# A change to a kernel

A Trainium2 kernel in Tile for eight cores. Each change is traced through the code before it is run; then its result is given, and at the end why.

## The inputs

From the reference program:

~~~python
kernel_name = 'mk_prb_d1_jaxref_r8_58298f'
_drawn_inputs = setup_float32
def setup_float32(seed: int=0):
    np.random.seed(seed)
    _w = jnp.asarray
    def _L0_attn_setup():
        import jax, jax.numpy as jnp
        import numpy as np
        N_HEAD = 16
        key = jax.random.key(0)
        k1, k2, k3, k4, k5 = jax.random.split(key, 5)
        B, T, C = (8, 256, 128)
        hs = C // N_HEAD
        return {'ids': jax.random.normal(k1, (B, T, C), dtype=jnp.float32), 'qkv_w': jax.random.normal(k2, (3 * hs, C), dtype=jnp.float32) * C ** (-0.5), 'qkv_b': jax.random.normal(k3, (3 * hs,), dtype=jnp.float32) * 0.02, 'proj_w': jax.random.normal(k4, (C, C), dtype=jnp.float32) * C ** (-0.5), 'proj_b': jax.random.normal(k5, (C,), dtype=jnp.float32) * 0.02}
    _L0_attn_in = _L0_attn_setup()
    def _L0_ffn_setup():
        import jax, jax.numpy as jnp
        import numpy as np
        B, T, D, FF, E, TOP_K = (4, 256, 128, 512, 8, 2)
        key = jax.random.key(0)
        k0, k1, k2, k3 = jax.random.split(key, 4)
        x = jax.random.normal(k0, (B, T, D), dtype=jnp.float32)
        router_w = jax.random.normal(k1, (E, D), dtype=jnp.float32) * D ** (-0.5)
        w1 = jax.random.normal(k2, (E, D, FF), dtype=jnp.float32) * D ** (-0.5)
        w2 = jax.random.normal(k3, (E, FF, D), dtype=jnp.float32) * FF ** (-0.5)
        return {'x': x, 'router_w': router_w, 'w1': w1, 'w2': w2}
    _L0_ffn_in = _L0_ffn_setup()
    _d = {'L0_attn_ids': _L0_attn_in['ids'], 'L0_attn_qkv_w': _L0_attn_in['qkv_w'], 'L0_attn_qkv_b': _L0_attn_in['qkv_b'], 'L0_attn_proj_w': _L0_attn_in['proj_w'], 'L0_attn_proj_b': _L0_attn_in['proj_b'], 'L0_ffn_router_w': _L0_ffn_in['router_w'], 'L0_ffn_w1': _L0_ffn_in['w1'], 'L0_ffn_w2': _L0_ffn_in['w2']}
    _x0 = _d['L0_attn_ids']
    _d['L0_attn_ids'] = jax.random.normal(jax.random.fold_in(jax.random.key(0), 1), (16, 256, 128), dtype=_x0.dtype)
    del _x0
    return _d
def setup_float32(seed=0):
    import zlib
    import numpy as np
    out = dict(_drawn_inputs(seed))
    spreads = {}
    factors = {'L0_attn_proj_b': 198.065,
     'L0_ffn_router_w': 8.0,
     'L0_ffn_w1': 7.826,
     'L0_ffn_w2': 7.146,
     'L0_attn_qkv_b': 2.726}
    for name, (base, spread) in spreads.items():
        noise = np.random.default_rng([zlib.crc32(name.encode()), seed]).standard_normal(out[name].shape)
        drawn = base * np.exp(spread * noise) if base else spread * noise
        out[name] = jnp.asarray(drawn.astype(out[name].dtype))
    for name, factor in factors.items():
        out[name] = (out[name] * factor).astype(out[name].dtype)
    return out
def setup_inputs():
    return {k: jnp.asarray(v).astype(jnp.bfloat16) for k, v in setup_float32(0).items()}
~~~

## The kernel

This version passes the check below.

~~~python
import numpy as np
import ml_dtypes
import concourse.bass as bass
from concourse import mybir
BF = mybir.dt.bfloat16
F32 = mybir.dt.float32
ALU = mybir.AluOpType
ACTF = mybir.ActivationFunctionType
AX = mybir.AxisListType
ET = mybir.EngineType
def input_shard_spec():
    return {"L0_attn_ids": (None, ("core_a", "core_b", "hbm"), None)}
def _consts():
    P = 128
    i = np.arange(P)
    b = np.arange(16)
    c1 = np.zeros((P, 288))
    c1[:, 0:128] = np.eye(P)
    c2 = c1[:, 128:]
    c2[:, 0:16] = (i % 16)[:, None] < b[None, :]
    c2[:, 16:32] = (i % 16)[:, None] == b[None, :]
    c2[:, 32:48] = (i // 8)[:, None] == b[None, :]
    c2[:, 48:52] = (i // 32)[:, None] == np.arange(4)[None, :]
    c2[:, 64:128] = np.broadcast_to((1024.0 * np.arange(8))[:, None], (8, 8)).reshape(64)
    def blk(n):
        return i[:, None] // n == i[None, :] // n
    cb = np.concatenate([
        blk(32) & (i[:, None] <= i[None, :]),
        blk(8) & (i[:, None] < i[None, :]),
        i[:, None] >= i[None, :],
        np.broadcast_to(np.arange(1, 65), (P, 64)),
    ], axis=1)
    perm = np.zeros((P, 2, 2, P), np.float32)
    for h in range(2):
        for u in range(2):
            perm[:, h, u, :] = 2 * i[:, None] + u - 128 * h == i[None, :]
    c3 = np.zeros((8, P, 9), np.float32)
    for pid in range(8):
        c3[pid, :, 0] = i // 16 < pid
        c3[pid, :, 1:9] = np.arange(8) < pid
    return (c1.astype(ml_dtypes.bfloat16), cb.astype(ml_dtypes.bfloat16), c3,
            perm.reshape(P, 512).astype(ml_dtypes.bfloat16))
def kernel(tc, ins, outs):
    nc = tc.nc
    x, out = ins["L0_attn_ids"], outs[0]
    qkv_w, qkv_b = ins["L0_attn_qkv_w"], ins["L0_attn_qkv_b"]
    proj_w, proj_b = ins["L0_attn_proj_w"], ins["L0_attn_proj_b"]
    rw, w1, w2 = ins["L0_ffn_router_w"], ins["L0_ffn_w1"], ins["L0_ffn_w2"]
    c1_np, cb_np, c3_np, perm_np = _consts()
    perm_d = nc.inline_tensor(perm_np, name="perm_d")
    cb_d = nc.inline_tensor(cb_np, name="cb_d")
    c1_d = nc.inline_tensor(c1_np, name="c1_d")
    c3_d = nc.inline_tensor(c3_np, name="c3_d")
    with (
        tc.sbuf_pool(name="sb", bufs=1) as sb,
        tc.sbuf_pool(name="hp", bufs=6) as hp,
        tc.psum_pool(name="pu", bufs=2) as pu,
        tc.psum_pool(name="py", bufs=2) as py,
        tc.psum_pool(name="ps", bufs=1) as ps,
        tc.psum_pool(name="pm", bufs=1) as pm,
        tc.manual_schedule(engines={ET.PE, ET.Activation, ET.DVE, ET.SP, ET.Pool}),
    ):
        xs = sb.tile([128, 4, 128], BF, name="xs")
        c12 = sb.tile([128, 288], BF, name="c12")
        ident, c2 = c12[:, 0:128], c12[:, 128:288]
        cb = sb.tile([128, 448], BF, name="cb")
        perm = sb.tile([128, 2, 2, 128], BF, name="perm")
        xsd = sb.tile([128, 2, 128], BF, name="xsd")
        c3 = sb.tile([128, 9], F32, name="c3")
        wsm = sb.tile([8, 4, 128], BF, name="wsm")
        pw = sb.tile([128, 128], BF, name="pw")
        w8a = sb.tile([128, 128], BF, name="w8a")
        nc.gpsimd.memset(w8a[:], 0.0)
        qb = sb.tile([1, 24], BF, name="qb")
        w1s = sb.tile([128, 8, 512], BF, name="w1s")
        w2s = sb.tile([128, 8, 512], BF, name="w2s")
        call = sb.tile([128, 8], BF, name="call")
        sall = sb.tile([128, 8, 8], F32, name="sall")
        every = [sb.tile([64, 16, 128], BF, name=f"every{t}") for t in range(2)]
        every.append(sb.tile([128, 8, 256], BF, name="every2"))
        nc.sync.dma_start(out=xs[:].rearrange("p t c -> p (t c)"),
                          in_=x[:, :, :].rearrange("b (q t) c -> (b q) (t c)", t=4))
        nc.sync.dma_start(out=c12[:], in_=c1_d[:, :])
        pid = nc.scalar.partition_id()
        nc.scalar.dma_start(out=c3[:], in_=c3_d[bass.ds(pid, 1), :, :].rearrange("o p f -> p (o f)"))
        nc.sync.dma_start(out=wsm[:, 3, :], in_=rw[:, :])
        nc.sync.dma_start(out=wsm[:, 0:3, :], in_=qkv_w[:, :].rearrange("(g r) c -> r g c", g=3))
        def load_w1(e):
            nc.sync.dma_start(out=w1s[:, e, :], in_=w1[e, :, :])
        def load_w2(e):
            nc.sync.dma_start(out=w2s[:, e, :], in_=w2[e, :, :].rearrange("(p k) d -> p (k d)", k=4))
        load_w1(0)
        load_w1(1)
        load_w2(0)
        nc.sync.dma_start(out=qb[:], in_=qkv_b[None, :])
        load_w2(1)
        load_w1(2)
        nc.sync.dma_start(out=cb[:], in_=cb_d[:, :])
        nc.sync.dma_start(out=pw[:], in_=proj_w[:, :])
        load_w1(3)
        load_w2(2)
        nc.sync.dma_start(out=w8a[8:9, :], in_=proj_b[None, :])
        load_w2(3)
        load_w1(4)
        load_w2(4)
        nc.sync.dma_start(out=perm[:].rearrange("p h u m -> p (h u m)"), in_=perm_d[:, :])
        load_w1(5)
        load_w2(5)
        xq = x[:, :, :].rearrange("b (q t) c -> (b q) t c", t=4)
        for h in range(2):
            nc.sync.dma_start(out=xsd[:, h, :], in_=xq[64 * h:64 * h + 64, 0:2, :])
        for e in (6, 7):
            load_w1(e)
            load_w2(e)
        bdi, bd8, low, slot = cb[:, 0:128], cb[:, 128:256], cb[:, 256:384], cb[:, 384:448]
        thr = c2[:, 64:128].rearrange("p (c e) -> p c e", c=8)
        eps = sb.tile([128, 1], F32, name="eps")
        nc.vector.memset(eps[:], 1e-5)
        ones = sb.tile([128, 256], BF, name="ones")
        nc.vector.memset(ones[:], 1.0)
        junk = sb.tile([128, 1], F32, name="junk")
        nc.scalar.activation(junk[:], eps[:], ACTF.Sqrt)
        zz = sb.tile([128, 8], F32, name="zz")
        nc.vector.memset(zz[:], 0.0)
        cx = sb.tile([128, 8], BF, name="cx")
        nc.vector.memset(cx[:], 0.0)
        cum = sb.tile([128, 4, 9], F32, name="cum")
        nc.vector.memset(cum[:], 0.0)
        ohT = sb.tile([128, 512], BF, name="ohT")
        vt = sb.tile([128, 4, 128], BF, name="vt")
        kr = sb.tile([128, 512], BF, name="kr")
        w8b = sb.tile([128, 128], BF, name="w8b")
        spre = sb.tile([128, 128], BF, name="spre")
        warm = pu.tile([128, 256], F32, name="warm", tag="up")
        misc = pm.tile([128, 512], F32, name="misc")
        def warm_up(n, w=256):
            for _ in range(n):
                nc.tensor.matmul(warm[:, 0:w], ones[:, 0:128], ones[:, 0:w], start=True, stop=True)
        warm_up(9)
        cc = tc.collective(replica_groups=[list(range(8))],
                           shared_outs=[call[:], sall[:]] + [t_[:] for t_ in every], sems=6)
        with cc as cc:
            st = sb.tile([128, 4, 6], F32, name="st")
            mv = sb.tile([128, 4, 2], F32, name="mv")
            std = sb.tile([128, 2], F32, name="std")
            ve = sb.tile([128, 2], F32, name="ve")
            mhalf = sb.tile([128, 2], F32, name="mhalf")
            nc.gpsimd.memset(mhalf[:], -0.5)
            for z in (vt[:].rearrange("p t c -> p (t c)"), kr[:], w8b[:], spre[:], ohT[:]):
                nc.gpsimd.memset(z, 0.0)
            nc.gpsimd.memset(ohT[0:9, :], 1.0)
            rstd = sb.tile([128, 4], F32, name="rstd")
            xn = sb.tile([128, 4, 128], BF, name="xn")
            xnT = sb.tile([128, 512], BF, name="xnT")
            xn4 = xnT[:].rearrange("c (p t) -> c t p", t=4)
            xnd = xnT[:].rearrange("c (p t) -> c p t", t=4)[:, :, 0:2]
            xT = sb.tile([128, 512], BF, name="xT")
            wTs = sb.tile([128, 4, 8], BF, name="wTs")
            def stats(ts):
                for t in ts:
                    nc.vector.bn_stats(out=st[:, t, :], in_=xs[:, t, :])
            def aggr(ts):
                for t in ts:
                    nc.vector.bn_aggr(out=mv[:, t, :], in_=st[:, t, :])
            def norm(ts):
                for t in ts:
                    nc.vector.tensor_scalar(xn[:, t, :], xs[:, t, :], mv[:, t, 0:1], rstd[:, t:t + 1],
                                            ALU.subtract, ALU.mult)
            def xn_transpose(b):
                xnT_ps = ps.tile([128, 256], BF, name="xnT_ps", tag="ps")
                for t in range(2):
                    nc.tensor.transpose(xnT_ps[:, t * 128:(t + 1) * 128], xn[:, 2 * b + t, :], ident)
                nc.vector.tensor_copy(xn4[:, 2 * b:2 * b + 2, :], xnT_ps[:].rearrange("c (u p) -> c u p", u=2))
            L16 = sb.tile([128, 16], BF, name="L16")
            nc.gpsimd.tensor_scalar(L16[:], c2[:, 16:32], c3[:, 0:1], None, ALU.mult)
            nc.gpsimd.tensor_tensor(L16[:], L16[:], c2[:, 0:16], ALU.add)
            Ls = sb.tile([128, 16, 8], BF, name="Ls")
            nc.gpsimd.tensor_copy(Ls[:], L16[:, :, None].to_broadcast([128, 16, 8]))
            stats((0, 1))
            aggr((0, 1))
            nc.scalar.activation(std[:], mv[:, 0:2, 1], ACTF.Sqrt, bias=eps[:])
            nc.scalar.activation(junk[:], eps[:], ACTF.Gelu)
            stats((2, 3))
            warm_up(3)
            xT_ps = pu.tile([128, 512], BF, name="xT_ps", tag="up")
            for t in range(4):
                nc.tensor.transpose(xT_ps[:, t * 128:(t + 1) * 128], xs[:, t, :], ident)
            warm_up(1)
            wT_ps = py.tile([128, 4, 8], BF, name="wT_ps", tag="y")
            for g in range(4):
                nc.tensor.transpose(wT_ps[:, g, :], wsm[:, g, :], ident[0:8, 0:8])
            warm_up(1, 128)
            nc.vector.reciprocal(rstd[:, 0:2], std[:])
            aggr((2,))
            norm((0, 1))
            nc.vector.tensor_copy(wTs[:], wT_ps[:])
            nc.vector.tensor_copy(xT[:], xT_ps[:])
            xn_transpose(0)
            aggr((3,))
            nc.vector.tensor_scalar(ve[:], mv[:, 2:4, 1], 1e-5, None, ALU.add)
            nc.gpsimd.tensor_tensor(rstd[:, 2:4], ve[:], mhalf[:], ALU.pow)
            wr = sb.tile([128, 2, 128], BF, name="wr")
            nc.gpsimd.tensor_copy(wr[:].rearrange("o g (b d) -> o g b d", b=16),
                                  wTs[:, 0:2, None, :].to_broadcast([128, 2, 16, 8]))
            units = ([((0, e), (1, e)) for e in range(5)] + [((2, e), (2, e + 1)) for e in (0, 2, 4, 6)] +
                     [((0, 5), (0, 6)), ((0, 7), (1, 5)), ((1, 6), (1, 7))])
            last = len(units) - 1
            ups, hs, ys, bank = {}, {}, {}, {}
            slots = sb.tile([128, 64, 16], BF, name="slots")
            nc.gpsimd.tensor_copy(slots[:], slot[:, :, None].to_broadcast([128, 64, 16]))
            xg = [sb.tile([128, 4, 2, 64], BF, name=f"xg{j}") for j in range(2)]
            S = sb.tile([128, 64, 16], BF, name="S")
            wS = [sb.tile([128, 4, 2, 64], BF, name=f"wS{j}") for j in range(2)]
            PT = sb.tile([128, 8, 128], BF, name="PT")
            yb = [sb.tile([128, 2, 128], BF, name=f"yb{j}") for j in range(4)]
            def up(u):
                ups[u] = pu.tile([128, 1024], F32, name="up", tag="up")
                both = units[u][0][1] == units[u][1][1]
                for j, (t, e) in enumerate(units[u][:1] if both else units[u]):
                    w1v = w1s[:, e, :].rearrange("d (p k) -> d k p", k=4)
                    n = 256 if both else 128
                    if both:
                        rhs = xnd
                    elif t < 2:
                        rhs = xnd[:, 64 * t:64 * t + 64, :]
                    else:
                        rhs = xg[e // 4][:, e % 4, :, :].rearrange("d t s -> d (t s)")
                    for k in range(4):
                        o = (j * 4 + k) * n
                        nc.tensor.matmul(ups[u][:, o:o + n], w1v[:, k, :], rhs, start=True, stop=True)
            def gel(u):
                hs[u] = hp.tile([128, 1024], BF, name="h")
                p = ups.pop(u)
                if u == last:
                    nc.scalar.activation(hs[u][:, 0:512], p[:, 0:512], ACTF.Gelu)
                    nc.scalar.activation(hs[u][:, 512:1024], p[:, 512:1024], ACTF.Gelu)
                else:
                    nc.scalar.activation(hs[u][:], p[:], ACTF.Gelu)
            def down(u):
                if u % 2 == 0 or u > 3:
                    bank[0] = py.tile([128, 2, 2, 128], F32, name="y", tag="y")
                ys[u] = bank[0][:, u % 2, :, :]
                y = [ys[u][:, 0, :], ys[u][:, 1, :]]
                if u == last:
                    y2 = ps.tile([128, 128], F32, name="y2", tag="ps")
                    y[1] = y2[:]
                h = hs.pop(u)
                both = units[u][0][1] == units[u][1][1]
                for j, (t, e) in enumerate(units[u]):
                    for k in range(4):
                        o = k * 256 + j * 128 if both else (j * 4 + k) * 128
                        nc.tensor.matmul(y[j], h[:, o:o + 128], w2s[:, e, k * 128:(k + 1) * 128],
                                         start=(k == 0), stop=(k == 3))
                if units[u][0][0] < 2:
                    ys[u] = y
            acc = sb.tile([128, 2, 128], F32, name="acc")
            res = sb.tile([128, 4, 128], BF, name="res")
            W = sb.tile([128, 2, 8], F32, name="W")
            Wd = sb.tile([128, 2, 8], F32, name="Wd")
            at = sb.tile([128, 4, 128], F32, name="at")
            def accum(u):
                if units[u][0][0] == 2:
                    nc.vector.tensor_copy(yb[units[u][0][1] // 2][:], ys.pop(u))
                    return
                for (t, e), y in zip(units[u], ys.pop(u)):
                    w = Wd[:, t, e:e + 1]
                    if e == 0:
                        nc.vector.tensor_scalar(acc[:, t, :], y, w, None, ALU.mult)
                    else:
                        dst = res if e == 7 else acc
                        nc.vector.scalar_tensor_tensor(dst[:, t, :], y, w, acc[:, t, :], ALU.mult, ALU.add)
            def combine(u):
                for j, (_, e) in enumerate(units[u]):
                    for t in range(2):
                        nc.tensor.matmul(cts[t], PT[64 * t:64 * t + 64, e, :], yb[e // 2][64 * t:64 * t + 64, j, :],
                                         start=(e == 0), stop=(e == 7), skip_group_check=True)
            def send(i, t, b0, b1):
                n = 16 if t < 2 else 8
                src = res[:, t, :] if t < 2 else res[:, 2:4, :].rearrange("p u c -> p (u c)")
                dst = every[t][8 * b0:8 * b1, :, :]
                cc.remote_dma_broadcast_einops(dst, src[n * b0:n * b1, :], remote_sem=cc.sems[i],
                                               repeat="R (b i) f -> S (b R) i f", sizes={"i": n})
                cc.wait_inc(cc.sems[i], 16, acquire=[dst])
                ob = 8 * t if t < 2 else 0
                ov = out[ob + b0:ob + b1, :, :].rearrange("b (r q t) c -> (b r) q t c", r=8, t=4)
                ov = ov[:, :, 0:2, :] if t < 2 else ov[:, :, 2:4, :]
                nc.sync.dma_start(out=ov.rearrange("p q t c -> p q (t c)"),
                                  in_=dst.rearrange("p (q t) c -> p q (t c)", q=8))
            lg_ps = misc[:, 0:40].rearrange("p (t e) -> p t e", t=5)
            nc.tensor.matmul(lg_ps[:, 4, :], ones[:, 0:128], wTs[:, 3, :], start=True, stop=True)
            warm_up(1)
            for t in range(4):
                nc.tensor.matmul(lg_ps[:, t, :], xT[:, t * 128:(t + 1) * 128], wTs[:, 3, :],
                                 start=True, stop=True)
            warm_up(1, 128)
            up(0)
            up(1)
            ssum = sb.tile([128, 8], F32, name="ssum")
            nc.vector.tensor_copy(ssum[:], lg_ps[:, 4, :])
            lg = sb.tile([128, 4, 8], F32, name="lg")
            ms = sb.tile([128, 4, 8], F32, name="ms")
            nc.vector.tensor_tensor(ms[:], mv[:, :, 0:1].to_broadcast([128, 4, 8]),
                                    ssum[:, None, :].to_broadcast([128, 4, 8]), ALU.mult)
            nc.vector.tensor_tensor(lg[:], lg_ps[:, 0:4, :], ms[:], ALU.subtract)
            srt = sb.tile([128, 4, 8], F32, name="srt")
            for t in range(4):
                nc.vector.max(out=srt[:, t, :], in_=lg[:, t, :])
            dd = sb.tile([128, 4], F32, name="dd")
            nc.vector.tensor_tensor(dd[:], srt[:, :, 0], srt[:, :, 1], ALU.subtract)
            mask = sb.tile([128, 4, 8], BF, name="mask")
            nc.vector.tensor_tensor(mask[:], lg[:], srt[:, :, 1:2].to_broadcast([128, 4, 8]), ALU.is_ge)
            nc.vector.tensor_tensor(dd[:], dd[:], rstd[:], ALU.mult)
            norm((2, 3))
            filler = py.tile([128, 256], F32, name="filler", tag="y")
            def fill(n):
                for _ in range(n):
                    nc.tensor.matmul(filler[:], ones[:, 0:128], ones[:], start=True, stop=True)
            fill(3)
            cnt_ps = misc[0:16, 40:48]
            for t in range(4):
                nc.tensor.matmul(cnt_ps, c2[:, 32:48], mask[:, t, :],
                                 start=(t == 0), stop=(t == 3))
            cnt = sb.tile([16, 8], BF, name="cnt")
            nc.vector.tensor_copy(cnt[:], cnt_ps)
            cc.remote_dma_broadcast_einops(call[:], cnt[:], remote_sem=cc.sems[0], repeat="R b e -> S (R b) e")
            cc.wait_inc(cc.sems[0], 16, acquire=[call[:]])
            th = sb.tile([128, 4], F32, name="th")
            gel(0)
            nc.scalar.activation(th[:], dd[:], ACTF.Tanh, scale=0.5)
            gel(1)
            up(2)
            gel(2)
            xn_transpose(1)
            qbr = sb.tile([1, 2, 128], BF, name="qbr")
            nc.gpsimd.tensor_copy(qbr[:].rearrange("o g (b d) -> o g b d", b=16),
                                  qb[:, 0:16].rearrange("o (g d) -> o g d", g=2)[:, :, None, :]
                                  .to_broadcast([1, 2, 16, 8]))
            m1 = sb.tile([128, 4, 8], F32, name="m1")
            nc.vector.tensor_tensor(m1[:], lg[:], srt[:, :, 0:1].to_broadcast([128, 4, 8]), ALU.is_ge)
            kv4 = misc[:, 64:128].rearrange("p (t c) -> p t c", t=4)
            nc.tensor.matmul(kv4, ones[0:1, 0:128], qb[:, None, 8:24].to_broadcast([1, 4, 16]),
                             start=True, stop=False, skip_group_check=True)
            for t in range(4):
                nc.tensor.matmul(kv4[:, t, :], xnT[:, t * 128:(t + 1) * 128], wTs[:, 1:3, :],
                                 start=False, stop=(t == 3), skip_group_check=True)
            for g in range(2):
                nc.tensor.matmul(misc[:, 128 + g:129 + g], qbr[:, g, :], ones[0:1, 0:1], start=True, stop=True,
                                 skip_group_check=True)
            k_ps = ps.tile([128, 512], F32, name="k_ps", tag="ps")
            nc.tensor.matmul(k_ps[:], wr[:, 1, :], xnT[:], start=True, stop=True)
            up(3)
            nc.vector.scalar_tensor_tensor(m1[:], m1[:], 2.0, mask[:], ALU.mult, ALU.subtract)
            nc.vector.tensor_copy(vt[:, :, 0:8], kv4[:, :, 8:16])
            kx = sb.tile([128, 4, 4, 8], BF, name="kx")
            nc.vector.tensor_tensor(kx[:], kv4[:, :, None, 0:8].to_broadcast([128, 4, 4, 8]),
                                    c2[:, None, 48:52, None].to_broadcast([128, 4, 4, 8]), ALU.mult)
            qkb = sb.tile([128, 2], F32, name="qkb")
            nc.vector.tensor_copy(qkb[:], misc[:, 128:130])
            nc.scalar.activation(kr[0:8, :], k_ps[0:8, :], ACTF.Identity, bias=qkb[0:8, 1:2])
            gel(3)
            st_ps = misc[:, 136:144]
            for t in range(4):
                nc.tensor.matmul(st_ps[32 * t:32 * t + 32, :], kx[:, t, :, :], vt[:, t, 0:8],
                                 start=True, stop=True)
            wt = sb.tile([128, 4, 8], F32, name="wt")
            nc.vector.scalar_tensor_tensor(wt[:], m1[:], 0.5, th[:, :, None].to_broadcast([128, 4, 8]),
                                           ALU.mult, ALU.mult)
            nc.vector.scalar_tensor_tensor(wt[:], mask[:], 0.5, wt[:], ALU.mult, ALU.add)
            nc.vector.tensor_tensor_scan(cx[:, 1:8], call[:, 0:7], zz[:, 0:7], 0.0, ALU.add, ALU.add)
            pos_ps = misc[:, 144:176].rearrange("p (t e) -> p t e", t=4)
            def pos_mm(t0, t1, lhsT, rhs, start=False):
                if len(rhs.shape) == 2:
                    rhs = rhs[:, None, :].to_broadcast([128, t1 - t0, 8])
                nc.tensor.matmul(pos_ps[:, t0:t1, :], lhsT, rhs, start=start, stop=False, skip_group_check=True)
            for t in range(4):
                pos_mm(0, 4, bd8, mask[:, t, :], t == 0)
            for t in range(3):
                pos_mm(t + 1, 4, ident, mask[:, t, :])
            pos_mm(0, 4, Ls[:].rearrange("p b i -> p (b i)"), call[:])
            nc.tensor.matmul(pos_ps, ones[:, 0:128], cx[:, None, :].to_broadcast([128, 4, 8]),
                             start=False, stop=True, skip_group_check=True)
            with nc.allow_low_precision("bf16 weights feed a bf16 matmul"):
                nc.vector.reduce_sum(w8b[:, 0:8], pw[:].rearrange("c (h d) -> c d h", d=8), axis=AX.X)
            stt = sb.tile([128, 8], F32, name="stt")
            nc.vector.tensor_copy(stt[:], st_ps)
            cc.remote_dma_broadcast_einops(sall[:], stt[:], remote_sem=cc.sems[1], repeat="R p f -> S p R f")
            cc.wait_inc(cc.sems[1], 16, acquire=[sall[:]])
            ge = [sb.tile([128, 2, 8, 8], F32, name=f"ge{j}") for j in range(2)]
            for t in (2, 0):
                nc.vector.tensor_tensor(ge[t // 2][:], pos_ps[:, t:t + 2, None, :].to_broadcast([128, 2, 8, 8]),
                                        thr[:, None, :, :].to_broadcast([128, 2, 8, 8]), ALU.is_ge)
            for t in (2, 0):
                nc.vector.tensor_tensor(ge[t // 2][:], ge[t // 2][:],
                                        wt[:, t:t + 2, None, :].to_broadcast([128, 2, 8, 8]), ALU.mult)
            for t in (2, 0):
                nc.vector.reduce_sum(cum[:, t:t + 2, 0:8], ge[t // 2][:], axis=AX.X)
            Wb = sb.tile([128, 2, 8], BF, name="Wb")
            nc.vector.tensor_tensor(W[:], cum[:, 2:4, 0:8], cum[:, 2:4, 1:9], ALU.subtract)
            nc.vector.tensor_tensor(Wb[:], cum[:, 0:2, 0:8], cum[:, 0:2, 1:9], ALU.subtract)
            cm = sb.tile([128, 8, 2], BF, name="cm")
            nc.vector.tensor_scalar(cm[:], W[:].rearrange("p t c -> p c t"), 0.0, None, ALU.is_gt)
            down(0)
            up(4)
            q_ps = ps.tile([128, 512], F32, name="q_ps", tag="ps")
            nc.tensor.matmul(q_ps[:], wr[:, 0, :], xnT[:], start=True, stop=True)
            rk_ps = misc[:, 192:208]
            nc.tensor.matmul(rk_ps, low, cm[:].rearrange("p c t -> p (c t)"), start=True, stop=True)
            wd_ps = misc[:, 176:192].rearrange("p (h e) -> p h e", h=2)
            for h in range(2):
                for u in range(2):
                    nc.tensor.matmul(wd_ps[:, h, :], perm[:, h, u, :], Wb[:, u, :], start=(u == 0), stop=(u == 1))
            down(1)
            qr = sb.tile([128, 512], BF, name="qr")
            nc.scalar.activation(qr[:], q_ps[:], ACTF.Identity, bias=qkb[:, 0:1])
            qx = sb.tile([128, 512], BF, name="qx")
            nc.gpsimd.tensor_tensor(qx[:].rearrange("p (b i) -> p b i", b=16),
                                    qr[:].rearrange("p (b i) -> p b i", b=16),
                                    c2[:, 32:48, None].to_broadcast([128, 16, 32]), ALU.mult)
            gel(4)
            rv = sb.tile([128, 16], BF, name="rv")
            nc.vector.tensor_tensor(rv[:], rk_ps, cm[:].rearrange("p c t -> p (c t)"), ALU.mult)
            nc.vector.tensor_tensor(S[:], slots[:], rv[:, None, :].to_broadcast([128, 64, 16]), ALU.is_equal)
            Sv = S[:].rearrange("p s (c t) -> p c t s", t=2)
            for j in range(2):
                nc.gpsimd.tensor_tensor(wS[j][:], Sv[:, 4 * j:4 * j + 4, :, :],
                                        W[:, :, 4 * j:4 * j + 4].rearrange("p t c -> p c t")[:, :, :, None]
                                        .to_broadcast([128, 4, 2, 64]), ALU.mult)
            nc.vector.tensor_copy(Wd[:], wd_ps)
            y0 = ys.pop(0)
            for t in range(2):
                nc.scalar.activation(acc[:, t, :], y0[t], ACTF.Copy, scale=Wd[:, t, 0:1])
            sm = sb.tile([128, 8, 8], F32, name="sm")
            nc.vector.tensor_tensor(sm[:], sall[:], c3[:, 1:9, None].to_broadcast([128, 8, 8]), ALU.mult)
            with nc.allow_low_precision("bf16 state feeds a bf16 matmul"):
                nc.vector.reduce_sum(spre[:, 0:8], sm[:].rearrange("p r v -> p v r"), axis=AX.X)
            accum(1)
            down(2)
            xg_ps = pu.tile([128, 8, 2, 64], F32, name="xg_ps", tag="up")
            for c in (0, 4):
                for t in range(2):
                    nc.tensor.matmul(xg_ps[:, c:c + 4, t, :], xn[:, 2 + t, :], Sv[:, c:c + 4, t, :],
                                     start=True, stop=True, skip_group_check=True)
            for j in range(2):
                nc.scalar.copy(xg[j][:], xg_ps[:, 4 * j:4 * j + 4, :, :])
            wei_ps = ps.tile([128, 4, 128], F32, name="wei_ps", tag="ps")
            for t in range(4):
                nc.tensor.matmul(wei_ps[:, t, :], kr[:, t * 128:(t + 1) * 128], qr[:, t * 128:(t + 1) * 128],
                                 start=True, stop=True)
            down(3)
            wei = sb.tile([128, 4, 128], BF, name="wei")
            nc.vector.tensor_tensor(wei[:], wei_ps[:], bdi[:, None, :].to_broadcast([128, 4, 128]), ALU.mult)
            down(4)
            up(5)
            gel(5)
            accum(2)
            w8_ps = ps.tile([128, 128], BF, name="w8_ps", tag="ps")
            nc.tensor.transpose(w8_ps[:], w8b[:], ident)
            nc.vector.tensor_copy(w8a[0:8, :], w8_ps[0:8, :])
            accum(3)
            accum(4)
            oh_ps = ps.tile([128, 512], F32, name="oh_ps", tag="ps")
            nc.tensor.matmul(oh_ps[:], spre[:], qx[:], start=True, stop=False, skip_group_check=True)
            for t in range(4):
                nc.tensor.matmul(oh_ps[:, t * 128:(t + 1) * 128], vt[:, t, :], wei[:, t, :],
                                 start=False, stop=(t == 3), skip_group_check=True)
            oh_ps = oh_ps[0:8, :]
            oh3 = oh_ps.rearrange("v (p t) -> v p t", t=4)
            nc.scalar.copy(ohT[0:8, 0:256].rearrange("v (p u) -> v p u", u=2), oh3[:, :, 0:2])
            nc.scalar.copy(ohT[0:8, 256:512].rearrange("v (u p) -> v u p", u=2),
                           oh3[:, :, 2:4].rearrange("v p u -> v u p"))
            up(6)
            gel(6)
            down(5)
            accum(5)
            at_ps = ps.tile([128, 4, 128], F32, name="at_ps", tag="ps")
            for t in range(4):
                nc.tensor.matmul(at_ps[:, t, :], ohT[:, t * 128:(t + 1) * 128], w8a[:], start=True, stop=True)
            nc.vector.tensor_tensor(at[:, 0:2, :], at_ps[:, 0:2, :], xsd[:], ALU.add)
            nc.vector.tensor_tensor(at[:, 2:4, :], at_ps[:, 2:4, :], xs[:, 2:4, :], ALU.add)
            up(7)
            gel(7)
            down(6)
            accum(6)
            pt_ps = ps.tile([128, 8, 128], BF, name="pt_ps", tag="ps")
            for c in range(8):
                nc.tensor.transpose(pt_ps[:, c, :], wS[c // 4][:, c % 4, :, :].rearrange("p t s -> p (t s)"), ident)
            up(8)
            gel(8)
            nc.vector.tensor_copy(PT[:], pt_ps[:])
            down(7)
            accum(7)
            nc.vector.tensor_tensor(acc[:], acc[:], at[:, 0:2, :], ALU.add)
            up(9)
            gel(9)
            down(8)
            accum(8)
            up(10)
            gel(10)
            ct_ps = ps.tile([128, 128], F32, name="ct_ps", tag="ps")
            cts = [ct_ps[:], misc[:, 384:512]]
            for u in range(5, 9):
                combine(u)
            for t in range(2):
                nc.vector.tensor_tensor(res[:, 2 + t, :], cts[t], at[:, 2 + t, :], ALU.add)
            send(2, 2, 0, 16)
            down(9)
            accum(9)
            up(11)
            gel(11)
            down(10)
            accum(10)
            send(3, 0, 0, 8)
            down(11)
            accum(11)
            send(4, 1, 0, 4)
            send(5, 1, 4, 8)
~~~

## The check

Each version is built for the chip and then run in the instruction-level simulator with its race detector on. The run must end, and the outputs must be finite and agree with the reference within bounds. A version can fail by a data race, a semaphore race, a deadlock, NaN or inf, wrong values, a read of memory that it has not written, or a refusal by the build. The simulator fills memory that was never written with NaN and refuses most reads of bytes that still belong to an earlier tile. Tile gives a tile its slot at its first write; tiles of one tag take their slots in the order in which the code first writes them, while other ready work may be reordered; a deadlock over slots is found when the kernel is built. The race detector takes semaphore waits and drains, with what follows from them, as order. Queue order serves between TensorE's matmuls and transposes, except in the row-tile case below; on another engine it does not order a compute instruction's write after an earlier compute instruction's read, whatever the distance. It also counts as data races, when nothing orders them, two engines on one PSUM bank and 32-partition quadrant, reads included; two matmuls from different row tiles of one tiling mode into one bank and quadrant; and two Pool instructions in which different Q7 cores both read or both write the same 16 partitions, the cores being counted from each operand's start partition. A wait on an engine's compute instruction covers its earlier compute instructions. Most reads of SBUF or PSUM bytes last written under another tensor's name are refused, padding included.

## Change 1, to the kernel above

~~~diff
--- before.py
+++ after.py
@@ -429,10 +429,14 @@
             y0 = ys.pop(0)
             for t in range(2):
                 nc.scalar.activation(acc[:, t, :], y0[t], ACTF.Copy, scale=Wd[:, t, 0:1])
+            most = sb.tile([1, 1], F32, name="most")
+            nc.vector.reduce_max(most[:], rk_ps[0:1, :], axis=AX.X)
+            over = sb.tile([1, 1], mybir.dt.int32, name="over")
             sm = sb.tile([128, 8, 8], F32, name="sm")
             nc.vector.tensor_tensor(sm[:], sall[:], c3[:, 1:9, None].to_broadcast([128, 8, 8]), ALU.mult)
             with nc.allow_low_precision("bf16 state feeds a bf16 matmul"):
                 nc.vector.reduce_sum(spre[:, 0:8], sm[:].rearrange("p r v -> p v r"), axis=AX.X)
+            nc.vector.tensor_scalar(over[:], most[:], 64.0, None, ALU.is_gt)
             accum(1)
             down(2)
             xg_ps = pu.tile([128, 8, 2, 64], F32, name="xg_ps", tag="up")
@@ -477,6 +481,25 @@
                 nc.tensor.matmul(at_ps[:, t, :], ohT[:, t * 128:(t + 1) * 128], w8a[:], start=True, stop=True)
             nc.vector.tensor_tensor(at[:, 0:2, :], at_ps[:, 0:2, :], xsd[:], ALU.add)
             nc.vector.tensor_tensor(at[:, 2:4, :], at_ps[:, 2:4, :], xs[:, 2:4, :], ALU.add)
+            full = nc.values_load(over[0:1, 0:1], engines=[ET.PE, ET.Activation, ET.DVE], min_val=0, max_val=1,
+                                  skip_runtime_bounds_check_because="over is 0 or 1")
+            fh = sb.tile([128, 4, 128], BF, name="fh")
+            with tc.If(full > 0):
+                f_ps = ps.tile([128, 4, 128], F32, name="f_ps", tag="ps")
+                fy = misc[:, 384:512]
+                for t in range(2):
+                    for e in range(8):
+                        w1v = w1s[:, e, :].rearrange("d (p k) -> d k p", k=4)
+                        for k in range(4):
+                            nc.tensor.matmul(f_ps[:, k, :], w1v[:, k, :], xn4[:, 2 + t, :], start=True, stop=True)
+                        nc.scalar.activation(fh[:], f_ps[:], ACTF.Gelu)
+                        for k in range(4):
+                            nc.tensor.matmul(fy, fh[:, k, :], w2s[:, e, k * 128:(k + 1) * 128],
+                                             start=(k == 0), stop=(k == 3))
+                        nc.vector.scalar_tensor_tensor(at[:, 2 + t, :], fy, W[:, t, e:e + 1], at[:, 2 + t, :],
+                                                       ALU.mult, ALU.add)
+                for j in range(2):
+                    nc.vector.memset(wS[j][:], 0.0)
             up(7)
             gel(7)
             down(6)
~~~

### Trace

1. Hunks in order.
 - Hunk 1: `most` [1,1] F32 and `over` [1,1] int32, both new in `sb`. `reduce_max` reads `rk_ps[0:1, :]`, which is `misc` columns 192:208. A later `tensor_scalar` writes `over`. All of it is on DVE.
 - Hunk 2: `values_load` of `over` into PE, Activation and DVE, a new `fh` [128,4,128] BF in `sb`, and `tc.If(full > 0)`. The block takes one `f_ps` from tag "ps" (bufs=1), uses `misc[:, 384:512]` as `fy`, updates `at[:, 2:4, :]`, and memsets `wS[0]` and `wS[1]`. No collective semaphore is touched.

2. Meaning of row 0 of `rk_ps`. `low` is `i >= m` and is lhsT, so row m of `low.T @ cm` is the sum of `cm[i]` over i >= m. Row 0 sums all 128 partitions, giving the token count for each (c,t), 16 values in all. The rank in `rv` runs from 1 to that count, and `slots` offers 1..64. A count above 64 is exactly the case in which a token finds no slot, so 64.0 with `is_gt` is the right threshold: count 64 gives 0 and count 65 gives 1.

3. Legality of the detection. `reduce_max` on DVE has one PSUM input of [1,16] and an SBUF output of [1,1]. `over` receives 0.0 or 1.0 converted to int32, so 0 or 1, within `min_val=0, max_val=1`. `most` is written before `over` reads it, with `sm` and the `spre` reduction between. The Trainium skill's Vector engine page warns that the pipeline flush does not make a same-engine read-after-write safe and asks for a semaphore. Both tiles are tracked by Tile, which generates that wait.

4. Is another engine on the `misc` bank during the `reduce_max`? The last PE writes to `misc` before it are `rk_ps` and the four `wd_ps` matmuls. DVE's `tensor_copy(Wd[:], wd_ps)` comes earlier on the same queue and depends on those matmuls. The nearby ACT work, `acc` from `y0`, reads a py bank. The next PE write to `misc` is `fy` or the combine, and same-bank accesses within `misc` are serialized by Tile. No overlap is left.

5. Slot order of tag "ps". Around the insertion the first writes are `at_ps`, `f_ps`, `pt_ps`. `f_ps` needs `at_ps` released, and its two readers are the DVE adds printed just above the `If`. The last accesses to `f_ps` are the ACT Gelu of t=1, e=7. `pt_ps` is written by PE after `up(7)` and `down(6)`, all after the block. Does any earlier instruction need something from after the block? `at_ps` adds need `xsd` and `xs`, loaded by SP; `over` needs only DVE work from much earlier. No cycle. The bytes are 4 × 128 × 4 = 2048, one bank; PSUM stays at 4 + 2 + 1 + 1 = 8 banks.

6. Body, first trip t=0, e=0. `w1v[:, k, :]` is [128,128] and `xn4[:, 2, :]` is [128,128] with a step of 4 elements. The output `f_ps[:, k, :]` holds ff rows 4p+k by tokens. Four start/stop matmuls write disjoint columns of one bank; each is single, so a later start that clears bits destroys nothing. Gelu writes `fh`, then `fy` accumulates k=0..3 with `w2s[:, 0, 128k:128k+128]`, where row p of block k is ff 4p+k. The pairing agrees and the result is [token, d].

7. Middle trip t=0, e=4, and last t=1, e=7. At e=4 the `f_ps` write waits on the Gelu of e=3, `fh` on the matmuls that read it, and `fy` on the DVE read. All are tile dependencies. At the last trip `xn4[:, 3, :]` and `at[:, 3, :]` match. `xnT` for t=2,3 was written by `xn_transpose(1)`. `start` on `fy` clears the `misc` bank's bits, but `pos_ps`, `rk_ps` and `wd_ps` have all finished, and the combine of t=1 opens its own group later with `start=(e == 0)`.

8. Is `W[:, t, e:e+1]` the weight of expert e? `W[t,c]` is the weight of assignments whose position lies in chunk c. The existing `units` use `w1s[:, e]` on chunk e of `xg`, and `combine` uses `PT[..., e, :]` with `wS` built from `W[..., c]`. So dense evaluation weighted by `W` equals the routed sum. `scalar_tensor_tensor` has one PSUM tensor, an SBUF [128,1] scalar and SBUF `at`, all from partition 0.

9. Double counting if taken? `memset(wS[j])` makes `pt_ps`, then `PT`, zero; `combine` yields 0 times finite `yb`, and `res` takes `at` alone. If not taken, `wS` and `at` are unchanged. Both paths give valid values. Whether the drawn inputs exceed 64 cannot be counted from print; a mean of 128 × 2 / 8 = 32 suggests the skip.

10. Does the skipped path lose an order? The Pool multiply writes `wS`; inside, DVE's memset is the newest writer; afterwards PE transposes `wS`. If PE waited only on a conditional memset, and the wait for Pool sat inside the skipped block, the transposes would race with Pool. Tile treats the block as a discrete unit and owns all semaphores, so the block's entry dependencies and its exit have to hold for either outcome. The builder's lines for this are not printed. The same question applies to `at` and `misc`: `at` is written by DVE before the block and read by DVE after it.

11. Which engines branch? The body uses PE (matmul), Activation (Gelu) and DVE (`scalar_tensor_tensor`, `memset`), exactly the list in `values_load`. Pool and SP have no instruction inside, so no engine branches on an unloaded register. The value may differ by core, but no remote send or `cc.wait_inc` lies inside, so a core that takes the block only arrives later at `send`.

12. New names: `most` and `over` are written before their reads; `fh`, `f_ps` and `fy` are written by ACT or PE before each read. A skipped block leaves them unread. SBUF growth is about 1 KiB per partition.

13. Weighing: arithmetic, banks, slots and branch engines close. The riskiest new access is the conditional DVE memset of `wS` between the Pool write and the PE transpose, closed by Tile's ordering of the `tc.If` unit around `with tc.If(full > 0):`. A pass is the forecast, with a data race or a build refusal at the conditional as the residual risk.

Verdict before the run: it passes the check (chance of passing: 69 in 100).

### Result

The version passed the check.

## Why change 1 passed

A near version deadlocked:

~~~text
concourse.bass_interp.DeadlockException: Deadlock detected!
Tile fh_551 (needed by I-549, BassTileConditionalBlock from kernel.py::486) is waiting for a slot of tag 'h' of pool 'hp' (bufs=6); only 1 of that tag's slots is held (by h_525), but this control-flow block can't start until as many are free as its body uses.
If the tiles on a line above must be live at the same time, raise bufs= for their tag or give some of them another tag.
Core 0, ins I-761, InstMatmult from kernel.py::230 deadlocked waiting for instruction I-549, BassTileConditionalBlock from kernel.py::486 to start in instruction I-761
[cut]
~~~

From that version to this one:

~~~diff
--- before.py
+++ after.py
@@ -230,5 +230,5 @@
                         nc.tensor.matmul(ups[u][:, o:o + n], w1v[:, k, :], rhs, start=True, stop=True)
             def gel(u):
-                hs[u] = hp.tile([128, 1024], BF, name="h", tag="h")
+                hs[u] = hp.tile([128, 1024], BF, name="h")
                 p = ups.pop(u)
                 if u == last:
@@ -484,10 +484,10 @@
             full = nc.values_load(over[0:1, 0:1], engines=[ET.PE, ET.Activation, ET.DVE], min_val=0, max_val=1,
                                   skip_runtime_bounds_check_because="over is 0 or 1")
+            fh = sb.tile([128, 4, 128], BF, name="fh")
             with tc.If(full > 0):
+                f_ps = ps.tile([128, 4, 128], F32, name="f_ps", tag="ps")
+                fy = misc[:, 384:512]
                 for t in range(2):
                     for e in range(8):
-                        f_ps = pu.tile([128, 4, 128], F32, name="f_ps", tag="up")
-                        fh = hp.tile([128, 4, 128], BF, name="fh", tag="h")
-                        fy = py.tile([128, 128], F32, name="fy", tag="y")
                         w1v = w1s[:, e, :].rearrange("d (p k) -> d k p", k=4)
                         for k in range(4):
@@ -495,7 +495,7 @@
                         nc.scalar.activation(fh[:], f_ps[:], ACTF.Gelu)
                         for k in range(4):
-                            nc.tensor.matmul(fy[:], fh[:, k, :], w2s[:, e, k * 128:(k + 1) * 128],
+                            nc.tensor.matmul(fy, fh[:, k, :], w2s[:, e, k * 128:(k + 1) * 128],
                                              start=(k == 0), stop=(k == 3))
-                        nc.vector.scalar_tensor_tensor(at[:, 2 + t, :], fy[:], W[:, t, e:e + 1], at[:, 2 + t, :],
+                        nc.vector.scalar_tensor_tensor(at[:, 2 + t, :], fy, W[:, t, e:e + 1], at[:, 2 + t, :],
                                                        ALU.mult, ALU.add)
                 for j in range(2):
~~~

The easiest place to break was slot supply for the conditional body. The message states the rule: the block "can't start until as many are free as its body uses". In the near version the body took `fh` from tag "h" of `hp` (bufs=6), plus `f_ps` from "up" and `fy` from "y". At the `If`, one tile of "h", written by `gel(6)` and read by `down(6)` after the block, still held its slot; the message names `h_525`. With one of six held, five are free. The body makes 16 `fh` tiles (2 × 8), enough to use all six slots, and by the message the five free ones did not suffice. The holder is freed by a `down` that is written after the `If`, and PE there waits for the block: a cycle.

Here `fh = sb.tile([128, 4, 128], BF, name="fh")` has a tag of its own, whose one slot no other tile takes, and `fy = misc[:, 384:512]` takes no slot. Of the tags shared with other tiles the body asks for one slot: `f_ps` of tag "ps". The holder just before it, `at_ps`, has its last readers, the two DVE adds into `at`, just before `full`, and `pt_ps` is first written after the block. So the one slot is free when the block must start.

On a chip. No chip run of this version is shown, and a pass in the simulator leaves that open.

The trace in hindsight. The forecast was right. Step 5 decided it: `at_ps` is finished before the block and `pt_ps` starts after it. It checked "ps" without stating that the block needs all its slots at entry; step 12 gives `fh` as a new name without noting that it takes nothing from "h".

Step 12's "about 1 KiB per partition" holds: `fh` is 4 × 128 × 2 = 1024 bytes, and `most` and `over` add only 4 bytes each before padding. Step 5's "`over` needs only DVE work" leaves out the PE matmul of `rk_ps`, which `most` reads; that matmul too comes before the block, so the step's "No cycle" stands.

Step 10 rested on builder lines not printed; the pass settles that doubt only for the path that ran. Step 9's mean of 32 is a guess at the load; which path ran is not shown, so the taken arm's values may be not run.

When a `tc.If` body uses tagged tiles, count the slots of each tag held at its entry by tiles that the body does not use and whose last access comes after the block, and check that the rest covers the tiles of that tag that the body uses, or all `bufs` slots if it uses more than that.
